# Two-layer GNN (mean aggregation, then edge attention) as one hand-synchronised Bass program with on-chip edge bucketing, gathered messages and one-hot matmul sums

A Trainium2 kernel in raw Bass, reviewed for correctness before it was run.

## The reference

~~~python
import numpy as np
import jax
import jax.numpy as jnp
def _softmax(x, axis=-1):
    return jax.nn.softmax(x, axis=axis)
def _gelu(x):
    return jax.nn.gelu(x, approximate=True)
def _silu(x):
    return jax.nn.silu(x)
def _sigmoid(x):
    return jax.nn.sigmoid(x)
def _layernorm(x, axis=-1, eps=1e-05):
    m = jnp.mean(x, axis=axis, keepdims=True)
    v = jnp.var(x, axis=axis, keepdims=True)
    return (x - m) / jnp.sqrt(v + eps)
def _scatter_add(tgt, idx, src, axis=0):
    return tgt.at[idx].add(src)
def _segment_sum(src, seg, n):
    return jax.ops.segment_sum(src, seg, n)
kernel_name = 'mk_gnn_preln_d2_gnn_r8_da5cb5'
def setup_inputs(seed: int=0):
    np.random.seed(seed)
    _w = jnp.asarray
    def _rec_inputs():
        import jax
        import jax.numpy as jnp
        _gk = jax.random.key(seed)
        x = -0.0001006 + 1 * jax.random.normal(jax.random.fold_in(_gk, 1), (6250, 96), jnp.float32)
        src = jax.random.randint(jax.random.fold_in(_gk, 2), (100000,), 0, 6250, jnp.int32)
        dst = jnp.minimum((6250 * jax.random.uniform(jax.random.fold_in(_gk, 3), (100000,)) ** 2.0).astype(jnp.int32), 49999)
        _o = jnp.argsort(dst, stable=True)
        src = src[_o]
        dst = dst[_o]
        return (x, src, dst)
    x, src, dst = _rec_inputs()
    def _L0_gnn_setup():
        import jax, jax.numpy as jnp
        import numpy as np
        N_NODES = 6250
        N_EDGES = 100000
        IN_FEATS = 96
        OUT_FEATS = 96
        EPS = 1e-08
        key = jax.random.key(seed)
        k1, k2, k3, k4, k5 = jax.random.split(key, 5)
        feat = jax.random.normal(k1, (N_NODES, IN_FEATS), dtype=jnp.float32)
        src = jax.random.randint(k2, (N_EDGES,), 0, N_NODES, dtype=jnp.int32)
        dst = jax.random.randint(k3, (N_EDGES,), 0, N_NODES, dtype=jnp.int32)
        edge_index = jnp.stack([src, dst], axis=0)
        gain = float(np.sqrt(2.0))
        bound = gain * float(np.sqrt(6.0 / (IN_FEATS + OUT_FEATS)))
        W_self = jax.random.uniform(k4, (OUT_FEATS, IN_FEATS), minval=-bound, maxval=bound, dtype=jnp.float32)
        W_neigh = jax.random.uniform(k5, (OUT_FEATS, IN_FEATS), minval=-bound, maxval=bound, dtype=jnp.float32)
        return {'feat': feat, 'edge_index': edge_index, 'W_self': W_self, 'W_neigh': W_neigh}
    _L0_gnn_all = _L0_gnn_setup()
    _L0_gnn_in = {k: v for k, v in _L0_gnn_all.items() if k in ('W_self', 'W_neigh')}
    del _L0_gnn_all
    def _L1_gnn_setup():
        import jax, jax.numpy as jnp
        import numpy as np
        N_NODES = 6250
        N_EDGES = 100000
        D_MODEL = 96
        HEADS = 4
        key = jax.random.key(seed)
        ks = jax.random.split(key, 6)
        scale = 1.0 / np.sqrt(D_MODEL)
        return {'embeds': jax.random.normal(ks[0], (N_NODES, D_MODEL), dtype=jnp.float32), 'qW': jax.random.normal(ks[1], (D_MODEL, D_MODEL), dtype=jnp.float32) * scale, 'kW': jax.random.normal(ks[2], (D_MODEL, D_MODEL), dtype=jnp.float32) * scale, 'vW': jax.random.normal(ks[3], (D_MODEL, D_MODEL), dtype=jnp.float32) * scale, 'rows': jax.random.randint(ks[4], (N_EDGES,), 0, N_NODES, dtype=jnp.int32), 'cols': jax.random.randint(ks[5], (N_EDGES,), 0, N_NODES, dtype=jnp.int32)}
    _L1_gnn_all = _L1_gnn_setup()
    _L1_gnn_in = {k: v for k, v in _L1_gnn_all.items() if k in ('qW', 'kW', 'vW')}
    del _L1_gnn_all
    return {'x': x, 'src': src, 'dst': dst, 'L0_gnn_W_self': _L0_gnn_in['W_self'], 'L0_gnn_W_neigh': _L0_gnn_in['W_neigh'], 'L1_gnn_qW': _L1_gnn_in['qW'], 'L1_gnn_kW': _L1_gnn_in['kW'], 'L1_gnn_vW': _L1_gnn_in['vW']}
def reference(x, src, dst, L0_gnn_W_self, L0_gnn_W_neigh, L1_gnn_qW, L1_gnn_kW, L1_gnn_vW):
    import jax
    import jax.numpy as jnp
    def _L0_gnn_ref(feat, edge_index, W_self, W_neigh):
        import jax, jax.numpy as jnp
        import numpy as np
        N_NODES = 6250
        N_EDGES = 100000
        IN_FEATS = 96
        OUT_FEATS = 96
        EPS = 1e-08
        src = edge_index[0]
        dst = edge_index[1]
        msgs = feat[src]
        neigh_sum = jax.ops.segment_sum(msgs, dst, num_segments=N_NODES)
        degs = jax.ops.segment_sum(jnp.ones((edge_index.shape[1],), jnp.float32), dst, num_segments=N_NODES)
        h_neigh = (neigh_sum + EPS) / (degs[:, None] + EPS)
        rst = feat @ W_self.T + h_neigh @ W_neigh.T
        return rst
    def _L1_gnn_ref(embeds, qW, kW, vW, rows, cols):
        import jax, jax.numpy as jnp
        import numpy as np
        N_NODES = 6250
        N_EDGES = 100000
        D_MODEL = 96
        HEADS = 4
        nvar, d = embeds.shape
        dh = d // HEADS
        e = rows.shape[0]
        q = (embeds[rows] @ qW).reshape(e, HEADS, dh)
        k = (embeds[cols] @ kW).reshape(e, HEADS, dh)
        v = (embeds[cols] @ vW).reshape(e, HEADS, dh)
        scores = jnp.clip(jnp.einsum('ehd,ehd->eh', q, k), -10.0, 10.0)
        exp_s = jnp.exp(scores)
        norms = jax.ops.segment_sum(exp_s, rows, num_segments=nvar)[rows]
        w = exp_s / (norms + 1e-08)
        res = jax.ops.segment_sum(w[:, :, None] * v, rows, num_segments=nvar).reshape(nvar, d)
        return embeds + res
    edge_index = jnp.stack([src, dst])
    h = jnp.maximum(_layernorm(x, axis=-1), 0.0)
    x = x + _L0_gnn_ref(h, edge_index, L0_gnn_W_self, L0_gnn_W_neigh)
    h = jnp.maximum(_layernorm(x, axis=-1), 0.0)
    x = x + _L1_gnn_ref(h, L1_gnn_qW, L1_gnn_kW, L1_gnn_vW, src, dst)
    return x
_drawn_inputs = setup_inputs
def setup_inputs(seed=0):
    import zlib
    import numpy as np
    out = dict(_drawn_inputs(seed))
    spreads = {}
    factors = {}
    for name, (base, spread) in spreads.items():
        noise = np.random.default_rng([zlib.crc32(name.encode()), seed]).standard_normal(out[name].shape)
        drawn = base * np.exp(spread * noise) if base else spread * noise
        out[name] = jnp.asarray(drawn.astype(out[name].dtype))
    for name, factor in factors.items():
        out[name] = (out[name] * factor).astype(out[name].dtype)
    return out
~~~

## The kernel

A first version; none has passed the check yet.

The program runs both graph layers in one launch. It sorts the edges by 128-node bucket on chip: counts, prefix sums and one-hot matmuls scatter a packed code into PSUM, and the code is decoded into an index list and a local-row list. Each layer then gathers source rows by indirect DMA through a four-slot ring, sums them with one-hot matmuls, and adds the result into a per-bucket accumulator in SBUF. Dense projections, layer norms and the attention softmax sit between these passes, with counted semaphores joining the five engines.

~~~python
import concourse.bass as bass
from concourse import mybir
from contextlib import ExitStack
P = 128
N_NODES = 6250
N_EDGES = 100000
D = 96
HEADS = 4
DH = D // HEADS
EPS_LN = 1e-5
EPS = 1e-8
NB = -(-N_NODES // P)
NPAD = NB * P
TAIL = N_NODES - (NB - 1) * P
BLK = -(-(-(-N_EDGES // P)) // P)
GT = 4
RAWT = -(-(-(-N_EDGES // P)) // GT) * GT
TILES = -(-((N_EDGES + NB * (P - 1)) // P) // GT) * GT
GROUPS = TILES // GT
CHUNKS = RAWT // GT
RING = 4
W0 = D + 1
W1 = D + HEADS
NT7 = 7
STEPS7 = NB // NT7
HALF = 512
assert NB % NT7 == 0 and GROUPS % RING == 0 and CHUNKS % RING == 0
def gnn_program(nc, x, src, dst, w_self, w_neigh, qw, kw, vw, h_table, kv_table, out):
    f32, i32, f16 = mybir.dt.float32, mybir.dt.int32, mybir.dt.float16
    ALU = mybir.AluOpType
    ACT = mybir.ActivationFunctionType
    X = mybir.AxisListType.X
    with ExitStack() as ctx:
        def sb(name, shape, dt):
            return ctx.enter_context(nc.sbuf_tensor(name, shape, dt))
        def sem(name):
            return ctx.enter_context(nc.semaphore(name))
        iota_part_i = sb("iota_part_i", [P, 1], i32)
        iota_h = sb("iota_h", [P, TILES], f16)
        iota_f = sb("iota_f", [P, P], f32)
        iota_part = sb("iota_part", [P, 1], f32)
        ident = sb("ident", [P, P], f32)
        before = sb("before", [P, P], f32)
        ones = sb("ones", [P, P], f32)
        ones_h = sb("ones_h", [P, 1], f16)
        eps_col = sb("eps_col", [P, 1], f32)
        zeros_h = sb("zeros_h", [P, P], f16)
        ones_row = sb("ones_row", [P, RAWT], f32)
        w_rows = sb("w_rows", [D, 2, D], f32)
        w_in = sb("w_in", [D, 2, D], f32)
        w_qkv = sb("w_qkv", [D, 3 * D], f32)
        edge = [sb("edge_src", [P, BLK * P], f32), sb("edge_dst", [P, BLK * P], f32)]
        ints = sb("ints", [P, TILES], i32)
        bucket = sb("bucket", [P, RAWT], f32)
        mask = sb("mask", [P, RAWT], f32)
        scan = sb("scan", [P, TILES], f32)
        position = sb("position", [P, RAWT], f32)
        cols = sb("cols", [P, RAWT, 4], f32)
        counts = sb("counts", [P, NB], f32)
        tiles_i = sb("tiles_i", [P, NB], i32)
        tiles_f = sb("tiles_f", [P, NB], f32)
        tiles_end = sb("tiles_end", [P, NB], f32)
        base = sb("base", [P, NB], f32)
        end_col = sb("end_col", [P, 1], f32)
        past_end = sb("past_end", [P, TILES], f16)
        tile_bucket = sb("tile_bucket", [1, TILES], i32)
        cols_stage = sb("cols_stage", [P, RING, GT, 4], f32)
        hot_tile = sb("hot_tile", [P, 2, GT, TILES], f16)
        hot_row = sb("hot_row", [P, 2, GT, 2, P], f16)
        other_idx = sb("other_idx", [P, TILES], i32)
        local = sb("local", [P, TILES], f32)
        xs = sb("xs", [P, NB, D], f32)
        h = sb("h", [P, NB, D], f32)
        work = sb("work", [P, NB, D], f32)
        q = sb("q", [P, NB, D], f32)
        stat = sb("stat", [P, NB], f32)
        stat2 = sb("stat2", [P, NB], f32)
        acc = sb("acc", [P, NB, W1], f32)
        rec = sb("rec", [P, NB, HEADS], f32)
        idx_stage = sb("idx_stage", [P, RING, GT], i32)
        loc_stage = sb("loc_stage", [P, RING, GT], f32)
        msg = sb("msg", [P, RING, GT, 2 * D], f32)
        one_col = sb("one_col", [P, 1], f32)
        hot = sb("hot", [P, RING, GT, P], f32)
        hot_t = sb("hot_t", [P, 2, GT, P], f32)
        prod = sb("prod", [P, GT, D], f32)
        score = sb("score", [P, 2, GT * HEADS], f32)
        weighted = sb("weighted", [P, 2, GT, W1], f32)
        node_t = sb("node_t", [D, 2, NT7, P], f32)
        spare = q[:, :, :].rearrange("p t f -> p (t f)")
        EDGES = 2 * BLK * P
        raw = spare[:, 0:EDGES].bitcast(i32).rearrange("p (k b e) -> p k b e", k=2, b=BLK)
        raw_f = spare[:, EDGES:2 * EDGES].rearrange("p (k b e) -> p k b e", k=2, b=BLK)
        iota_i = spare[:, 2 * EDGES:2 * EDGES + TILES].bitcast(i32)
        node_stage = hot[:, :, :, :].rearrange("p r g e -> p (r g e)")[:, 0:2 * NT7 * D].rearrange("p (k t f) -> p k t f", k=2, t=NT7)
        kv_stage = msg[:, :, :, :].rearrange("p r g f -> p (r g f)")[:, 0:4 * NT7 * D].rearrange("p (k t f) -> p k t f", k=2, t=NT7)
        psA = ctx.enter_context(nc.psum_tensor("psA", [P, 2 * HALF], f32))
        psB = ctx.enter_context(nc.psum_tensor("psB", [P, 2 * HALF], f32))
        psC = ctx.enter_context(nc.psum_tensor("psC", [P, 2 * HALF], f32))
        psD = ctx.enter_context(nc.psum_tensor("psD", [P, 2 * HALF], f32))
        s_raw_set = sem("s_raw_set")
        s_edges_in = sem("s_edges_in")
        s_x_set = sem("s_x_set")
        s_x_in = sem("s_x_in")
        s_w_in = sem("s_w_in")
        s_iota = sem("s_iota")
        s_const = sem("s_const")
        s_dve = sem("s_dve")
        s_raw_f = sem("s_raw_f")
        s_edge_t = sem("s_edge_t")
        s_edge = sem("s_edge")
        s_w_t = sem("s_w_t")
        s_w_ready = sem("s_w_ready")
        s_centred = sem("s_centred")
        s_squared = sem("s_squared")
        s_var = sem("s_var")
        s_sd = sem("s_sd")
        s_h = sem("s_h")
        s_h_table = sem("s_h_table")
        s_counts = sem("s_counts")
        s_totals = sem("s_totals")
        s_tiles_end = sem("s_tiles_end")
        s_end_t = sem("s_end_t")
        s_past_end = sem("s_past_end")
        s_tile_bucket = sem("s_tile_bucket")
        s_cols = sem("s_cols")
        s_cols_staged = sem("s_cols_staged")
        s_code = sem("s_code")
        s_hot_cols = sem("s_hot_cols")
        s_scattered = sem("s_scattered")
        s_lists = sem("s_lists")
        s_acc_clear = sem("s_acc_clear")
        s_staged = sem("s_staged")
        s_gathered = [sem(f"s_gathered{i}") for i in range(RING)]
        s_hot = sem("s_hot")
        s_summed = sem("s_summed")
        s_added = sem("s_added")
        s_neigh = sem("s_neigh")
        s_node_staged = sem("s_node_staged")
        s_node_t = sem("s_node_t")
        s_node_t_in = sem("s_node_t_in")
        s_dense = sem("s_dense")
        s_x1 = sem("s_x1")
        s_kv = sem("s_kv")
        s_q = sem("s_q")
        s_kv_table = sem("s_kv_table")
        s_hot_t = sem("s_hot_t")
        s_hot_t_in = sem("s_hot_t_in")
        s_q_edge = sem("s_q_edge")
        s_clipped = sem("s_clipped")
        s_exp = sem("s_exp")
        s_weighted = sem("s_weighted")
        s_out_ready = sem("s_out_ready")
        s_out = sem("s_out")
        block = ctx.enter_context(nc.Block())
        def wait(eng, semaphore, value):
            if not isinstance(value, int) or value > 0:
                eng.wait_ge(semaphore, value)
        def rounds(eng, count, unroll, step):
            for n in range(unroll):
                step(n, n)
            with eng.Fori(1, count // unroll) as i:
                for u in range(unroll):
                    step(i * unroll + u, u)
        DST, SRC = 0, 1
        HOT_BEFORE = [0, GROUPS]
        bank = lambda ps, k: ps[:, k * HALF:(k + 1) * HALF]
        @block.sync
        def _(sp):
            full = (BLK - 1) * P * P
            rows = (N_EDGES - full) // P
            rest = N_EDGES - full - rows * P
            sp.wait_ge(s_raw_set, 1)
            for k, e in enumerate((src, dst)):
                sp.dma_start(raw[:, k, 0:BLK - 1, :], e[0:full].rearrange("(b p e) -> p b e", p=P, e=P)).then_inc(s_edges_in, 16)
                sp.dma_start(raw[0:rows, k, BLK - 1, :], e[full:full + rows * P].rearrange("(p e) -> p e", e=P)).then_inc(s_edges_in, 16)
                sp.dma_start(raw[rows:rows + 1, k, BLK - 1, 0:rest], e[full + rows * P:N_EDGES].rearrange("(p e) -> p e", p=1)).then_inc(s_edges_in, 16)
            sp.wait_ge(s_x_set, 1)
            sp.dma_start(xs[:, 0:NB - 1, :], x[0:(NB - 1) * P, :].rearrange("(t p) f -> p t f", p=P)).then_inc(s_x_in, 16)
            sp.dma_start(xs[0:TAIL, NB - 1, :], x[(NB - 1) * P:N_NODES, :]).then_inc(s_x_in, 16)
            sp.dma_start(w_rows[:, 0, :], w_self).then_inc(s_w_in, 16)
            sp.dma_start(w_rows[:, 1, :], w_neigh).then_inc(s_w_in, 16)
            for k, w in enumerate((qw, kw, vw)):
                sp.dma_start(w_qkv[:, k * D:(k + 1) * D], w).then_inc(s_w_in, 16)
            sp.wait_ge(s_h, 1)
            sp.dma_start(h_table.rearrange("(t p) f -> p t f", p=P), h[:, :, :]).then_inc(s_h_table, 16)
            for i in range(STEPS7):
                sp.wait_ge(s_kv, i + 1)
                sp.dma_start(kv_table[i * NT7 * P:(i + 1) * NT7 * P, :].rearrange("(t p) f -> p t f", p=P), kv_stage[:, i % 2, :, :]).then_inc(s_kv_table, 16)
            sp.wait_ge(s_out_ready, 1)
            sp.dma_start(out[0:(NB - 1) * P, :].rearrange("(t p) f -> p t f", p=P), work[:, 0:NB - 1, :]).then_inc(s_out, 16)
            sp.dma_start(out[(NB - 1) * P:N_NODES, :], work[0:TAIL, NB - 1, :]).then_inc(s_out, 16)
            sp.wait_ge(s_h_table, 16)
            sp.wait_ge(s_kv_table, 16 * STEPS7)
            sp.wait_ge(s_out, 32)
        @block.gpsimd
        def _(pool):
            nc.gpsimd.iota(iota_part_i[:, :], [[0, 1]], base=0, channel_multiplier=1).then_inc(s_iota, 1)
            nc.gpsimd.iota(iota_i[:, :], [[1, TILES]], base=0, channel_multiplier=0).then_inc(s_iota, 1)
            def gather_group(table, width, u):
                for g in range(GT):
                    nc.gpsimd.indirect_dma_start(
                        msg[:, u, g, 0:width], None, table,
                        bass.IndirectOffsetOnAxis(ap=idx_stage[:, u, g:g + 1], axis=0)).then_inc(s_gathered[u], 16)
            staged = pool.alloc_register("staged_goal")
            def gather_all(layer, table, width):
                pool.reg_mov(staged, layer * GROUPS + 1)
                with pool.Fori(0, GROUPS // RING) as _i:
                    for u in range(RING):
                        pool.wait_ge(s_staged, staged)
                        pool.reg_add(staged, staged, 1)
                        gather_group(table, width, u)
            pool.wait_ge(s_h_table, 16)
            gather_all(0, h_table, D)
            pool.wait_ge(s_kv_table, 16 * STEPS7)
            gather_all(1, kv_table, 2 * D)
        @block.scalar
        def _(act):
            copy = lambda o, i: nc.scalar.activation(o, i, ACT.Copy)
            def layer_norm_part(k):
                act.wait_ge(s_centred, k + 1)
                nc.scalar.activation(h[:, :, :], work[:, :, :], ACT.Square).then_inc(s_squared, 1)
                act.wait_ge(s_var, k + 1)
                nc.scalar.activation(stat2[:, :], stat[:, :], ACT.Sqrt, bias=eps_col[:, :], scale=1.0 / D).then_inc(s_sd, 1)
            def bucketing_part(k):
                act.wait_ge(s_cols, k + 1)
                def stage_cols(m, u):
                    wait(act, s_hot_cols, k * CHUNKS + m - RING + 1)
                    nc.scalar.copy(cols_stage[:, u, :, :], cols[:, bass.ds(m * GT, GT), :]).then_inc(s_cols_staged, 1)
                rounds(act, CHUNKS, RING, stage_cols)
            def stage_lists(layer, n, u):
                nc.scalar.copy(loc_stage[:, u, :], local[:, bass.ds(n * GT, GT)])
                nc.scalar.copy(idx_stage[:, u, :], other_idx[:, bass.ds(n * GT, GT)]).then_inc(s_staged, 1)
            act.wait_ge(s_x_in, 32)
            act.wait_ge(s_const, 1)
            layer_norm_part(0)
            bucketing_part(DST)
            act.wait_ge(s_lists, 1)
            def stage_group_0(n, u):
                wait(act, s_summed, n - RING + 1)
                stage_lists(0, n, u)
            rounds(act, GROUPS, RING, stage_group_0)
            act.wait_ge(s_neigh, 1)
            for i in range(STEPS7):
                wait(act, s_node_t, i)
                nc.scalar.copy(node_stage[:, 0, :, :], h[:, i * NT7:(i + 1) * NT7, :])
                nc.scalar.copy(node_stage[:, 1, :, :], work[:, i * NT7:(i + 1) * NT7, :]).then_inc(s_node_staged, 1)
                act.wait_ge(s_node_t, i + 1)
                wait(act, s_dense, i)
                copy(node_t[:, 0, :, :], psA[0:D, 0:NT7 * P].rearrange("p (t e) -> p t e", t=NT7)).then_inc(s_node_t_in, 1)
            act.wait_ge(s_x1, STEPS7)
            layer_norm_part(1)
            act.wait_ge(s_h, 2)
            for i in range(STEPS7):
                wait(act, s_node_t, STEPS7 + i)
                nc.scalar.copy(node_stage[:, 0, :, :], h[:, i * NT7:(i + 1) * NT7, :]).then_inc(s_node_staged, 1)
                act.wait_ge(s_node_t, STEPS7 + i + 1)
                wait(act, s_dense, STEPS7 + i)
                copy(node_t[:, 0, :, :], psA[0:D, 0:NT7 * P].rearrange("p (t e) -> p t e", t=NT7)).then_inc(s_node_t_in, 1)
            bucketing_part(SRC)
            act.wait_ge(s_lists, 2)
            for n in range(RING):
                stage_lists(1, n, n)
            def attend_group(n, u, more=True):
                if more:
                    act.wait_ge(s_hot_t, n + 2)
                    wait(act, s_q_edge, n)
                    nc.scalar.copy(hot_t[:, (u + 1) % 2, :, :],
                                   bank(psA, (u + 1) % 2).rearrange("p (g e) -> p g e", g=GT)).then_inc(s_hot_t_in, 1)
                act.wait_ge(s_clipped, n + 1)
                wait(act, s_summed, GROUPS + n - 1)
                nc.scalar.activation(weighted[:, u % 2, :, D:W1],
                                     score[:, u % 2, :].rearrange("p (g h) -> p g h", g=GT), ACT.Exp).then_inc(s_exp, 1)
            act.wait_ge(s_hot_t, 1)
            nc.scalar.copy(hot_t[:, 0, :, :], bank(psA, 0).rearrange("p (g e) -> p g e", g=GT)).then_inc(s_hot_t_in, 1)
            def restage(n, u):
                act.wait_ge(s_weighted, n + 1)
                act.wait_ge(s_hot, GROUPS + n + 1)
                stage_lists(1, n + RING, u)
            for n in range(RING):
                attend_group(n, n)
                restage(n, n)
            with act.Fori(1, GROUPS // RING - 1) as i:
                for u in range(RING):
                    attend_group(i * RING + u, u)
                    restage(i * RING + u, u)
            for u in range(RING):
                attend_group(GROUPS - RING + u, u, more=u < RING - 1)
        @block.vector
        def _(dve):
            chain = [0]
            def link(ins):
                chain[0] = chain[0] + 1
                ins.then_inc(s_dve, 1)
                dve.wait_ge(s_dve, chain[0])
            V = nc.vector
            V.memset(raw[:, :, BLK - 1, :], -1).then_inc(s_raw_set, 1)
            V.memset(xs[:, NB - 1, :], 0.0).then_inc(s_x_set, 1)
            V.memset(ones[:, :], 1.0)
            V.memset(ones_row[:, :], 1.0)
            V.memset(ones_h[:, :], 1.0)
            V.memset(zeros_h[:, :], 0.0)
            V.memset(eps_col[:, :], EPS_LN)
            V.memset(msg[:, :, :, D:W0], 1.0)
            dve.wait_ge(s_iota, 2)
            link(V.tensor_copy(iota_part[:, :], iota_part_i[:, :]))
            link(V.tensor_copy(iota_f[:, :], iota_i[:, 0:P]))
            V.tensor_copy(iota_h[:, :], iota_i[:, :])
            V.tensor_scalar(before[:, :], iota_f[:, :], iota_part[:, :], None, ALU.is_gt)
            V.tensor_scalar(ident[:, :], iota_f[:, :], iota_part[:, :], None, ALU.is_equal).then_inc(s_const, 1)
            dve.wait_ge(s_edges_in, 96)
            V.tensor_copy(raw_f[:, :, :, :], raw[:, :, :, :]).then_inc(s_raw_f, 1)
            for k in range(2):
                dve.wait_ge(s_edge_t, k + 1)
                V.tensor_copy(edge[k][:, :], psB[:, 0:BLK * P] if k == 0 else psC[:, 0:BLK * P]).then_inc(s_edge, 1)
            dve.wait_ge(s_w_t, 1)
            V.tensor_copy(w_in[:, :, :], psD[0:D, 0:2 * D].rearrange("p (w f) -> p w f", w=2)).then_inc(s_w_ready, 1)
            dve.wait_ge(s_w_ready, 1)
            dve.wait_ge(s_edge, 2)
            bc = lambda ap, n: ap.unsqueeze(2).to_broadcast([P, NB, n])
            def layer_norm(k, source):
                link(V.tensor_reduce(stat[:, :], source[:, :, :], X, ALU.add))
                link(V.tensor_scalar(stat[:, :], stat[:, :], 1.0 / D, None, ALU.mult))
                V.tensor_tensor(work[:, :, :], source[:, :, :], bc(stat[:, :], D), ALU.subtract).then_inc(s_centred, 1)
                dve.wait_ge(s_squared, k + 1)
                V.tensor_reduce(stat[:, :], h[:, :, :], X, ALU.add).then_inc(s_var, 1)
                dve.wait_ge(s_sd, k + 1)
                link(V.reciprocal(stat[:, :], stat2[:, :]))
                link(V.tensor_tensor(work[:, :, :], work[:, :, :], bc(stat[:, :], D), ALU.mult))
                V.tensor_scalar(h[:, :, :], work[:, :, :], 0.0, None, ALU.max).then_inc(s_h, 1)
                dve.wait_ge(s_h, k + 1)
            def bucket_edges(k, key, other):
                keys, others = key[:, 0:RAWT], other[:, 0:RAWT]
                link(V.tensor_copy(ints[:, 0:RAWT], keys))
                link(V.tensor_scalar(ints[:, 0:RAWT], ints[:, 0:RAWT], 7, None, ALU.arith_shift_right))
                link(V.tensor_copy(bucket[:, :], ints[:, 0:RAWT]))
                link(V.tensor_copy(ints[:, 0:RAWT], others))
                link(V.tensor_scalar(ints[:, 0:RAWT], ints[:, 0:RAWT], 10, None, ALU.arith_shift_right))
                link(V.tensor_copy(mask[:, :], ints[:, 0:RAWT]))
                link(V.scalar_tensor_tensor(scan[:, 0:RAWT], mask[:, :], -1024.0, others, ALU.mult, ALU.add))
                link(V.tensor_scalar(cols[:, :, 3], scan[:, 0:RAWT], 1.0 / 1024.0, None, ALU.mult))
                link(V.scalar_tensor_tensor(scan[:, 0:RAWT], bucket[:, :], -128.0, keys, ALU.mult, ALU.add))
                link(V.tensor_scalar(scan[:, 0:RAWT], scan[:, 0:RAWT], 1.0, 8.0, ALU.add, ALU.mult))
                link(V.tensor_tensor(cols[:, :, 2], scan[:, 0:RAWT], mask[:, :], ALU.add))
                start = chain[0]
                with dve.Fori(0, NB) as b:
                    chain[0] = b * 1 + start
                    link(V.tensor_scalar(mask[:, :], bucket[:, :], iota_f[:, bass.ds(b, 1)], None, ALU.is_equal, ALU.add,
                                         accum_out=counts[:, bass.ds(b, 1)]))
                chain[0] = start + NB
                link(V.memset(position[:, :], 0.0))
                V.tensor_copy(tiles_f[:, :], counts[:, :]).then_inc(s_counts, 1)
                dve.wait_ge(s_totals, k + 1)
                link(V.tensor_scalar(tiles_i[:, :], psB[:, NB:2 * NB], P - 1.0, None, ALU.add))
                link(V.tensor_scalar(tiles_i[:, :], tiles_i[:, :], 7, None, ALU.arith_shift_right))
                link(V.tensor_copy(tiles_f[:, :], tiles_i[:, :]))
                V.tensor_tensor_scan(tiles_end[:, :], ones[:, 0:NB], tiles_f[:, :], 0.0, ALU.mult, ALU.add).then_inc(s_tiles_end, 1)
                dve.wait_ge(s_tiles_end, k + 1)
                link(V.tensor_tensor(base[:, :], tiles_end[:, :], tiles_f[:, :], ALU.subtract))
                link(V.scalar_tensor_tensor(base[:, :], base[:, :], float(P), psB[:, 0:NB], ALU.mult, ALU.add))
                dve.wait_ge(s_end_t, k + 1)
                link(V.tensor_copy(end_col[0:NB, :], psD[0:NB, 0:1]))
                V.tensor_scalar(past_end[0:NB, :], iota_h[0:NB, :], end_col[0:NB, :], None, ALU.is_ge).then_inc(s_past_end, 1)
                dve.wait_ge(s_tile_bucket, k + 1)
                V.tensor_scalar(tile_bucket[:, :], psC[0:1, 0:TILES], NB - 1.0, None, ALU.min)
                start = chain[0]
                with dve.Fori(0, NB) as b:
                    chain[0] = b * 4 + start
                    link(V.tensor_scalar(mask[:, :], bucket[:, :], iota_f[:, bass.ds(b, 1)], None, ALU.is_equal))
                    link(V.tensor_tensor_scan(scan[:, 0:RAWT], ones_row[:, :], mask[:, :], base[:, bass.ds(b, 1)], ALU.mult, ALU.add))
                    link(V.tensor_tensor(scan[:, 0:RAWT], scan[:, 0:RAWT], mask[:, :], ALU.mult))
                    link(V.tensor_tensor(position[:, :], position[:, :], scan[:, 0:RAWT], ALU.add))
                chain[0] = start + 4 * NB
                link(V.tensor_scalar(position[:, :], position[:, :], -1.0, None, ALU.add))
                link(V.tensor_copy(ints[:, 0:RAWT], position[:, :]))
                link(V.tensor_scalar(ints[:, 0:RAWT], ints[:, 0:RAWT], 7, None, ALU.arith_shift_right))
                link(V.tensor_copy(cols[:, :, 1], ints[:, 0:RAWT]))
                V.scalar_tensor_tensor(cols[:, :, 0], cols[:, :, 1], -128.0, position[:, :], ALU.mult, ALU.add).then_inc(s_cols, 1)
                def scatter_chunk(m, u):
                    dve.wait_ge(s_cols_staged, k * CHUNKS + 1 + m)
                    wait(dve, s_scattered, k * CHUNKS + m - 1)
                    for g in range(GT):
                        c = lambda j: cols_stage[:, u, g, j:j + 1]
                        V.tensor_scalar(hot_tile[:, u % 2, g, :], iota_h[:, :], c(1), None, ALU.is_equal)
                        V.tensor_scalar(hot_row[:, u % 2, g, 0, :], iota_h[:, 0:P], c(0), c(2), ALU.is_equal, ALU.mult)
                        last = V.tensor_scalar(hot_row[:, u % 2, g, 1, :], iota_h[:, 0:P], c(0), c(3), ALU.is_equal, ALU.mult)
                    last.then_inc(s_hot_cols, 1)
                rounds(dve, CHUNKS, RING, scatter_chunk)
                dve.wait_ge(s_code, k + 1)
                code = scan[:, :].bitcast(i32)
                link(V.tensor_scalar(code, psA[:, 0:TILES], 1024.0, None, ALU.mult))
                link(V.tensor_scalar(ints[:, :], code, 13, None, ALU.arith_shift_right))
                link(V.tensor_scalar(other_idx[:, :], code, 8191, None, ALU.bitwise_and))
                V.tensor_scalar(local[:, :], ints[:, :], -1.0, None, ALU.add).then_inc(s_lists, 1)
            def make_hot(layer, n, u):
                dve.wait_ge(s_staged, layer * GROUPS + 1 + n)
                for g in range(GT):
                    last = V.tensor_scalar(hot[:, u, g, :], iota_f[:, :], loc_stage[:, u, g:g + 1], None, ALU.is_equal)
                last.then_inc(s_hot, 1)
            bucket_regs = [dve.alloc_register(f"bucket{g}") for g in range(GT)]
            def add_group(layer, n, u, width, ps):
                for g in range(GT):
                    dve.reg_load(bucket_regs[g], tile_bucket[0:1, bass.ds(n * GT + g, 1)])
                dve.wait_ge(s_summed, layer * GROUPS + 1 + n)
                for g in range(GT):
                    b = dve.snap(bucket_regs[g], min_val=0, max_val=NB - 1)
                    sums = acc[:, bass.ds(b, 1), 0:width].rearrange("p a f -> p (a f)")
                    V.tensor_tensor(sums, sums, bank(ps, u % 2)[:, g * W1:g * W1 + width], ALU.add).then_inc(s_added, 1)
                    dve.wait_ge(s_added, layer * TILES + 1 + g + n * GT)
            dve.wait_ge(s_x_in, 32)
            layer_norm(0, xs)
            bucket_edges(DST, edge[1], edge[0])
            link(V.memset(acc[:, :, :], 0.0))
            dve.wait_ge(s_lists, 1)
            def sum_step(n, u):
                make_hot(0, n, u)
                add_group(0, n, u, W0, psB)
            rounds(dve, GROUPS, RING, sum_step)
            deg = acc[:, :, D:W0].rearrange("p t o -> p (t o)")
            link(V.tensor_scalar(stat[:, :], deg, EPS, None, ALU.add))
            link(V.reciprocal(stat[:, :], stat[:, :]))
            link(V.tensor_scalar(work[:, :, :], acc[:, :, 0:D], EPS, None, ALU.add))
            V.tensor_tensor(work[:, :, :], work[:, :, :], bc(stat[:, :], D), ALU.mult).then_inc(s_neigh, 1)
            PER = HALF // D
            for i in range(STEPS7):
                dve.wait_ge(s_node_t, i + 1)
                wait(dve, s_dense, i)
                V.tensor_copy(node_t[:, 1, :, :], psB[0:D, 0:NT7 * P].rearrange("p (t e) -> p t e", t=NT7)).then_inc(s_node_t_in, 1)
                dve.wait_ge(s_dense, i + 1)
                for k, (a, b) in enumerate(((0, PER), (PER, NT7))):
                    xt = xs[:, i * NT7 + a:i * NT7 + b, :]
                    last = V.tensor_tensor(xt, xt, bank(psC, k)[:, 0:(b - a) * D].rearrange("p (t f) -> p t f", f=D), ALU.add)
                last.then_inc(s_x1, 1)
            dve.wait_ge(s_x1, STEPS7)
            layer_norm(1, xs)
            for i in range(STEPS7):
                dve.wait_ge(s_dense, STEPS7 + i + 1)
                if i >= 2:
                    dve.wait_ge(s_kv_table, 16 * (i - 1))
                for k, (a, b) in enumerate(((0, PER), (PER, NT7))):
                    V.tensor_copy(q[:, i * NT7 + a:i * NT7 + b, :], bank(psB, k)[:, 0:(b - a) * D].rearrange("p (t f) -> p t f", f=D))
                for k in range(4):
                    a, b = 2 * k, min(2 * k + 2, NT7)
                    last = V.tensor_copy(kv_stage[:, i % 2, a:b, :], bank(psC if k < 2 else psD, k % 2)[:, 0:(b - a) * 2 * D].rearrange("p (t f) -> p t f", f=2 * D))
                last.then_inc(s_kv, 1)
            dve.wait_ge(s_kv, STEPS7)
            bucket_edges(SRC, edge[0], edge[1])
            link(V.memset(acc[:, :, :], 0.0))
            dve.wait_ge(s_lists, 2)
            make_hot(1, 0, 0)
            steps = [0]
            def attend_step(n, u, first=False, more=True):
                if more:
                    make_hot(1, n + 1, (u + 1) % RING)
                dve.wait_ge(s_q_edge, n + 1)
                dve.wait_ge(s_gathered[u], gathered(n, u))
                start = chain[0]
                link(V.tensor_tensor(prod[:, :, :], bank(psB, u % 2)[:, 0:GT * D].rearrange("p (g f) -> p g f", g=GT),
                                     msg[:, u, :, 0:D], ALU.mult))
                link(V.tensor_reduce(score[:, u % 2, :], prod[:, :, :].rearrange("p g (h d) -> p (g h) d", d=DH), X, ALU.add))
                V.tensor_scalar(score[:, u % 2, :], score[:, u % 2, :], -10.0, 10.0, ALU.max, ALU.min).then_inc(s_clipped, 1)
                if not first:
                    add_group(1, n - 1, u - 1, W1, psC)
                dve.wait_ge(s_exp, n + 1)
                for g in range(GT):
                    e = weighted[:, u % 2, g, D:W1]
                    last = V.tensor_tensor(weighted[:, u % 2, g, 0:D].rearrange("p (h d) -> p h d", h=HEADS),
                                           msg[:, u, g, D:2 * D].rearrange("p (h d) -> p h d", h=HEADS),
                                           e.unsqueeze(2).to_broadcast([P, HEADS, DH]), ALU.mult)
                last.then_inc(s_weighted, 1)
            per_step = 2
            def gathered(n, u):
                return 16 * GT * (GROUPS // RING) + 16 * GT * ((n - u) // RING + 1 if isinstance(n, int) else 0)
            before_loop = chain[0]
            for n in range(RING):
                attend_step(n, n, first=n == 0)
            rounds_in = 16 * GT * (GROUPS // RING)
            with dve.Fori(1, GROUPS // RING - 1) as i:
                gathered = lambda n, u: i * (16 * GT) + (rounds_in + 16 * GT)
                for u in range(RING):
                    chain[0] = i * (per_step * RING) + (before_loop + per_step * u)
                    attend_step(i * RING + u, u)
            chain[0] = before_loop + per_step * (GROUPS - RING)
            gathered = lambda n, u: 2 * rounds_in
            for u in range(RING):
                attend_step(GROUPS - RING + u, u, more=u < RING - 1)
            add_group(1, GROUPS - 1, RING - 1, W1, psC)
            link(V.tensor_scalar(rec[:, :, :], acc[:, :, D:W1], EPS, None, ALU.add))
            link(V.reciprocal(rec[:, :, :], rec[:, :, :]))
            link(V.tensor_tensor(xs[:, :, :], xs[:, :, :], h[:, :, :], ALU.add))
            for hd in range(HEADS):
                V.tensor_tensor(work[:, :, hd * DH:(hd + 1) * DH], acc[:, :, hd * DH:(hd + 1) * DH],
                                rec[:, :, hd:hd + 1].to_broadcast([P, NB, DH]), ALU.mult).then_inc(s_dve, 1)
            chain[0] += HEADS
            dve.wait_ge(s_dve, chain[0])
            V.tensor_tensor(work[:, :, :], work[:, :, :], xs[:, :, :], ALU.add).then_inc(s_out_ready, 1)
        @block.tensor
        def _(pe):
            mm = nc.tensor.matmul
            pe.wait_ge(s_const, 1)
            pe.wait_ge(s_raw_f, 1)
            for k, ps in ((0, psB), (1, psC)):
                for b in range(BLK):
                    last = nc.tensor.transpose(ps[:, b * P:(b + 1) * P], raw_f[:, k, b, :], ident[:, :])
                last.then_inc(s_edge_t, 1)
            pe.wait_ge(s_w_in, 80)
            for k in range(2):
                last = nc.tensor.transpose(psD[0:D, k * D:(k + 1) * D], w_rows[:, k, :], ident[0:D, 0:D])
            last.then_inc(s_w_t, 1)
            def bucketing_part(k):
                pe.wait_ge(s_counts, k + 1)
                pe.wait_ge(s_edge, 2)
                mm(psB[:, 0:NB], before[:, :], counts[:, :], start=True, stop=True)
                mm(psB[:, NB:2 * NB], ones[:, :], counts[:, :], start=True, stop=True).then_inc(s_totals, 1)
                pe.wait_ge(s_tiles_end, k + 1)
                mm(psD[0:NB, 0:1], tiles_end[0:1, :], ones[0:1, 0:1], start=True, stop=True).then_inc(s_end_t, 1)
                pe.wait_ge(s_past_end, k + 1)
                mm(psC[0:1, 0:HALF], ones_h[0:NB, :], past_end[0:NB, 0:HALF], start=True, stop=True)
                mm(psC[0:1, HALF:TILES], ones_h[0:NB, :], past_end[0:NB, HALF:TILES], start=True, stop=True).then_inc(s_tile_bucket, 1)
                wait(pe, s_node_t_in, k * 3 * STEPS7)
                for lo, hi in ((0, HALF), (HALF, TILES)):
                    mm(psA[:, lo:hi], zeros_h[:, :], iota_h[:, lo:hi], start=True, stop=False)
                def scatter_chunk(m, u):
                    pe.wait_ge(s_hot_cols, k * CHUNKS + 1 + m)
                    for g in range(GT):
                        for part in range(2):
                            for lo, hi in ((0, HALF), (HALF, TILES)):
                                last = mm(psA[:, lo:hi], hot_row[:, u % 2, g, part, :], hot_tile[:, u % 2, g, lo:hi],
                                          start=False, stop=False)
                    last.then_inc(s_scattered, 1)
                rounds(pe, CHUNKS, RING, scatter_chunk)
                for lo, hi in ((0, HALF), (HALF, TILES)):
                    last = mm(psA[:, lo:hi], zeros_h[:, :], iota_h[:, lo:hi], start=False, stop=True)
                last.then_inc(s_code, 1)
            bucketing_part(DST)
            def sum_group(n, u):
                pe.wait_ge(s_hot, n + 1)
                pe.wait_ge(s_gathered[u], gathered(n, u))
                wait(pe, s_added, (n - 1) * GT)
                for g in range(GT):
                    last = mm(bank(psB, u % 2)[:, g * W1:g * W1 + W0], hot[:, u, g, :], msg[:, u, g, 0:W0], start=True, stop=True)
                last.then_inc(s_summed, 1)
            gathered = lambda n, u: 16 * GT
            for n in range(RING):
                sum_group(n, n)
            with pe.Fori(1, GROUPS // RING) as i:
                gathered = lambda n, u: i * (16 * GT) + 16 * GT
                for u in range(RING):
                    sum_group(i * RING + u, u)
            pe.wait_ge(s_w_ready, 1)
            PER = HALF // D
            for i in range(STEPS7):
                pe.wait_ge(s_node_staged, i + 1)
                wait(pe, s_node_t_in, 2 * i)
                for k, ps in ((0, psA), (1, psB)):
                    for t in range(NT7):
                        last = nc.tensor.transpose(ps[0:D, t * P:(t + 1) * P], node_stage[:, k, t, :], ident[:, :])
                last.then_inc(s_node_t, 1)
                pe.wait_ge(s_node_t_in, 2 * (i + 1))
                wait(pe, s_x1, i)
                for t in range(NT7):
                    o = bank(psC, t // PER)[:, (t % PER) * D:(t % PER + 1) * D]
                    mm(o, node_t[:, 0, t, :], w_in[:, 0, :], start=True, stop=False)
                    last = mm(o, node_t[:, 1, t, :], w_in[:, 1, :], start=False, stop=True)
                last.then_inc(s_dense, 1)
            for i in range(STEPS7):
                pe.wait_ge(s_node_staged, STEPS7 + i + 1)
                for t in range(NT7):
                    last = nc.tensor.transpose(psA[0:D, t * P:(t + 1) * P], node_stage[:, 0, t, :], ident[:, :])
                last.then_inc(s_node_t, 1)
                pe.wait_ge(s_node_t_in, 2 * STEPS7 + i + 1)
                wait(pe, s_kv, i)
                for t in range(NT7):
                    mm(bank(psB, t // PER)[:, (t % PER) * D:(t % PER + 1) * D], node_t[:, 0, t, :], w_qkv[:, 0:D], start=True, stop=True)
                    last = mm(bank(psC if t < 4 else psD, t // 2 % 2)[:, (t % 2) * 2 * D:(t % 2 + 1) * 2 * D], node_t[:, 0, t, :],
                              w_qkv[:, D:3 * D], start=True, stop=True)
                last.then_inc(s_dense, 1)
            bucketing_part(SRC)
            q_regs = [pe.alloc_register(f"q_bucket{g}") for g in range(GT)]
            def transpose_hot(n, u):
                pe.wait_ge(s_hot, GROUPS + 1 + n)
                wait(pe, s_hot_t_in, n - 1)
                for g in range(GT):
                    last = nc.tensor.transpose(bank(psA, u % 2)[:, g * P:(g + 1) * P], hot[:, u, g, :], ident[:, :])
                last.then_inc(s_hot_t, 1)
            def q_of_edges(n, u):
                for g in range(GT):
                    pe.reg_load(q_regs[g], tile_bucket[0:1, bass.ds(n * GT + g, 1)])
                pe.wait_ge(s_hot_t_in, n + 1)
                wait(pe, s_clipped, n - 1)
                for g in range(GT):
                    b = pe.snap(q_regs[g], min_val=0, max_val=NB - 1)
                    last = mm(bank(psB, u % 2)[:, g * D:(g + 1) * D], hot_t[:, u % 2, g, :],
                              q[:, bass.ds(b, 1), :].rearrange("p a f -> p (a f)"), start=True, stop=True)
                last.then_inc(s_q_edge, 1)
            def sum_weighted(n, u):
                pe.wait_ge(s_weighted, n + 1)
                wait(pe, s_added, n * GT - GT + TILES)
                for g in range(GT):
                    last = mm(bank(psC, u % 2)[:, g * W1:(g + 1) * W1], hot[:, u, g, :], weighted[:, u % 2, g, :], start=True, stop=True)
                last.then_inc(s_summed, 1)
            pe.wait_ge(s_lists, 2)
            transpose_hot(0, 0)
            q_of_edges(0, 0)
            def attend_step(n, u, more=True):
                if more:
                    transpose_hot(n + 1, (u + 1) % RING)
                    q_of_edges(n + 1, (u + 1) % RING)
                sum_weighted(n, u)
            for n in range(RING):
                attend_step(n, n)
            with pe.Fori(1, GROUPS // RING - 1) as i:
                for u in range(RING):
                    attend_step(i * RING + u, u)
            for u in range(RING):
                attend_step(GROUPS - RING + u, u, more=u < RING - 1)
def kernel(x, src, dst, L0_gnn_W_self, L0_gnn_W_neigh, L1_gnn_qW, L1_gnn_kW, L1_gnn_vW):
    import numpy as np
    import concourse.bacc as bacc
    from concourse.bass_utils import run_bass_kernel_spmd
    nc = bacc.Bacc("TRN2", target_bir_lowering=False, num_devices=1)
    given = dict(x=x, src=src, dst=dst, w_self=L0_gnn_W_self, w_neigh=L0_gnn_W_neigh, qw=L1_gnn_qW, kw=L1_gnn_kW, vw=L1_gnn_vW)
    arrays, args = {}, []
    for name, a in given.items():
        a = np.ascontiguousarray(a)
        arrays["in_" + name] = a
        args.append(nc.dram_tensor("in_" + name, a.shape, mybir.dt.from_np(a.dtype), kind="ExternalInput").ap())
    h_table = nc.dram_tensor("h_table", (NPAD, D), mybir.dt.float32, kind="Internal").ap()
    kv_table = nc.dram_tensor("kv_table", (NPAD, 2 * D), mybir.dt.float32, kind="Internal").ap()
    out = nc.dram_tensor("out", (N_NODES, D), mybir.dt.float32, kind="ExternalOutput").ap()
    gnn_program(nc, *args, h_table, kv_table, out)
    r = run_bass_kernel_spmd(nc, [arrays], core_ids=[0])
    return r.results[0]["out"]
~~~

## The check

The check is the build for the chip, then a run in the instruction-level simulator with its race detector on. The run must end, and the outputs must be finite and agree with the reference within bounds. The ways it can end:

A. it passes
B. a data race: two accesses to the same memory (SBUF, PSUM or DRAM) that nothing orders, a PSUM bank conflict among them
C. a semaphore race: a wait that different increments can meet, or an increment or clear that is not ordered with a wait and can change what the wait sees
D. deadlock or hang: instructions wait on each other for ever, whether the build finds the cycle, the simulator stops, or the run times out
E. NaN or inf turns up in an output or on the way
F. wrong values: finite, but they differ from the reference by more than the check allows
G. a read of memory that was never written or still holds another tile's data, or an access out of bounds
H. the build refuses the kernel: no space, an operand or instruction that the hardware rules do not allow, or a check of the builder such as low-precision accumulation
I. the chip stops the program with an error

## The review, before the run

Sizes: NB=49, RAWT=784, CHUNKS=196, TILES=832, GROUPS=208, 52 ring rounds. The bucket padding bound gives at most 829 tiles, so 832 suffices.

**Space.** The SBUF tensors add to about 208.7 kB per partition. The Trainium skill's SBUF page leaves about 208 KiB (212,992 bytes), so they fit with roughly 4 kB spare. PSUM is four two-bank tensors, all eight banks. Every matmul output stays in one bank: `t*P` splits at 512, five 96-wide blocks take 480 columns, two 192-wide blocks take 384.

**Aliases.** `raw`, `raw_f` and `iota_i` lie in `q`, whose first write comes after layer 0. `node_stage` lies in `hot`, written after `s_neigh` and dead before `make_hot(1, ...)`. `kv_stage` lies in `msg`; layer-1 gathers wait for all 112 counts of `s_kv_table`. All safe.

**Bucketing.** Part 0 is at most 1031 and part 1 is low/1024, both exact in fp16. Their sum needs 21 bits, exact in fp32. Pads get position -1, so their `hot_tile` row is zero; empty slots decode to index 0, local -1. `hot_tile` slots wait for `k * CHUNKS + m - 1`, and chunk m-2 is the previous user. `cols_stage` waits for `m - RING + 1`. Safe.

**Layer 0.** Staging group n waits for `s_summed` at n-3, which covers `idx_stage`, `loc_stage` and `msg`. PSUM reuse waits for `(n - 1) * GT` adds. Each gather slot has its own semaphore, and the next round cannot issue until its 64 counts are consumed. Safe.

**Dense steps.** In phase one `s_node_t_in` takes one increment each from ACT and DVE per step. PE waits for the full 2(i+1) before either can run ahead. Phase two reaches 21, matching `k * 3 * STEPS7`. Safe.

**Attention.** `hot_t`, `score`, `weighted` and the psA, psB and psC banks alternate by two, and each wait covers group n-2. `hot` slot n+1 is free because `add_group(n-2)` already waited for its sum. `restage` waits for both `s_weighted` and `s_hot`. PE issues the transpose and q matmul for n+1 before summing n, so no cycle forms. The `chain` arithmetic is two links per step, correct at loop entry and exit. The last gather wait is 6656 = 2·64·52.

**Same-engine DVE dependences.** Each read of a just-written tile has a `link`, or a self-wait such as `s_tiles_end`, `s_h` or `s_added`.

**Initialisation and numerics.** Tail rows of `xs` and `raw` are set before their DMAs; msg column 96 is preset to one. Degree, softmax and final residual formulas match the reference.

**Least trusted place.** The two-buffer write-back of `kv_stage`:
`sp.dma_start(kv_table[...], kv_stage[:, i % 2, :, :]).then_inc(s_kv_table, 16)`
against, on DVE, `dve.wait_ge(s_kv_table, 16 * (i - 1))`.

At i=2 DVE needs DMA 0 to have finished reading buffer 0, and waits for 16. DVE has already raised `s_kv` to 2, so SP may have issued DMA 1 as well. Nothing on SP waits for DMA 0 first: that loop waits only on `s_kv`. Up to 32 increments are therefore possible before the wait, and 16 can come from DMA 1 or from a mix. The same holds for i=3 to 6: i transfers may be issued while the wait asks for i-1.

The Trainium skill's "DMA: Bandwidth & Descriptors" says completion is not FIFO per issuing engine and asks for one semaphore per in-flight slot. The gathers follow that through `s_gathered[u]`; this write-back does not. Other multi-DMA waits (96, 32, 80, 112) ask for the whole total. If the detector treats transfers of one queue as ordered, this place passes.

**Builder risk.** Size-1 merges such as `"p t o -> p (t o)"` on a strided slice, and `accum_out` with no second scalar, rest on API behaviour not visible here.

Chances: A 0.29, B 0.08, C 0.45, D 0.03, E 0.01, F 0.04, G 0.02, H 0.07, I 0.01.

Forecast: C

## The result

The version failed with a semaphore race.

~~~text
SemaphoreRace: DVE (I-1585) waits for semaphore $148 s_kv_table >= 16, which can be met by SP (I-70) (incremented it to 16) and also by SP (I-72) (incremented it to 32): on hardware the wait may pass after either.
~~~

## The repair

A later version passed the same check. Against the failing version:

~~~diff
--- before.py
+++ after.py
@@ -143,7 +143,7 @@
         s_x1 = sem("s_x1")
         s_kv = sem("s_kv")
         s_q = sem("s_q")
-        s_kv_table = sem("s_kv_table")
+        s_kv_table = [sem(f"s_kv_table{i}") for i in range(2)]
         s_hot_t = sem("s_hot_t")
         s_hot_t_in = sem("s_hot_t_in")
         s_q_edge = sem("s_q_edge")
@@ -186,12 +186,13 @@
             sp.dma_start(h_table.rearrange("(t p) f -> p t f", p=P), h[:, :, :]).then_inc(s_h_table, 16)
             for i in range(STEPS7):
                 sp.wait_ge(s_kv, i + 1)
-                sp.dma_start(kv_table[i * NT7 * P:(i + 1) * NT7 * P, :].rearrange("(t p) f -> p t f", p=P), kv_stage[:, i % 2, :, :]).then_inc(s_kv_table, 16)
+                sp.dma_start(kv_table[i * NT7 * P:(i + 1) * NT7 * P, :].rearrange("(t p) f -> p t f", p=P), kv_stage[:, i % 2, :, :]).then_inc(s_kv_table[i % 2], 16)
             sp.wait_ge(s_out_ready, 1)
             sp.dma_start(out[0:(NB - 1) * P, :].rearrange("(t p) f -> p t f", p=P), work[:, 0:NB - 1, :]).then_inc(s_out, 16)
             sp.dma_start(out[(NB - 1) * P:N_NODES, :], work[0:TAIL, NB - 1, :]).then_inc(s_out, 16)
             sp.wait_ge(s_h_table, 16)
-            sp.wait_ge(s_kv_table, 16 * STEPS7)
+            for j in range(2):
+                sp.wait_ge(s_kv_table[j], 16 * len(range(j, STEPS7, 2)))
             sp.wait_ge(s_out, 32)
         @block.gpsimd
         def _(pool):
@@ -212,7 +213,8 @@
                         gather_group(table, width, u)
             pool.wait_ge(s_h_table, 16)
             gather_all(0, h_table, D)
-            pool.wait_ge(s_kv_table, 16 * STEPS7)
+            for j in range(2):
+                pool.wait_ge(s_kv_table[j], 16 * len(range(j, STEPS7, 2)))
             gather_all(1, kv_table, 2 * D)
         @block.scalar
         def _(act):
@@ -436,7 +438,7 @@
             for i in range(STEPS7):
                 dve.wait_ge(s_dense, STEPS7 + i + 1)
                 if i >= 2:
-                    dve.wait_ge(s_kv_table, 16 * (i - 1))
+                    dve.wait_ge(s_kv_table[i % 2], 16 * (i // 2))
                 for k, (a, b) in enumerate(((0, PER), (PER, NT7))):
                     V.tensor_copy(q[:, i * NT7 + a:i * NT7 + b, :], bank(psB, k)[:, 0:(b - a) * D].rearrange("p (t f) -> p t f", f=D))
                 for k in range(4):
~~~

## Why

**The fault.** One counter served two buffers whose transfers can be in flight together. SP writes back step i with

`sp.wait_ge(s_kv, i + 1)`
`sp.dma_start(kv_table[...], kv_stage[:, i % 2, :, :]).then_inc(s_kv_table, 16)`

(first argument shortened). DVE guards the reuse of a `kv_stage` slot with

`if i >= 2:`
`    dve.wait_ge(s_kv_table, 16 * (i - 1))`

The bound assumes that the first i-1 completions counted are those of transfers 0 to i-2. Nothing enforces that, because SP's loop waits only on `s_kv`. It has no wait of its own on `s_kv_table`.

**The arithmetic.** The loop is unrolled Python, and only the trip i=2 gives `16 * (i - 1)` = 16, so the reported wait belongs to that trip. Before it, DVE has issued `last.then_inc(s_kv, 1)` for i=0 and i=1. The wait on `s_dense` in front of it also implies that PE has seen `s_kv` at 2.

SP may therefore already have issued transfers 0 and 1, worth 32 increments. DVE wants transfer 0, which reads slot 0, but a total of 16 does not identify it. This is the message: `s_kv_table >= 16` "can be met by SP (I-70) (incremented it to 16) and also by SP (I-72) (incremented it to 32)". By code order those two are the first two transfers of the loop.

Trips 3 to 6 have the same shape. At trip i, transfers 0 to i-1 may be issued, 16·i increments, while DVE asks for 16·(i-1). The tool stopped at the first; that the others would be reported is arithmetic, not run.

**The repair.** It makes `s_kv_table` a list of two. SP increments `s_kv_table[i % 2]`, and DVE waits with

`dve.wait_ge(s_kv_table[i % 2], 16 * (i // 2))`

At i=2 this asks slot 0 for 16. Only transfer 0 can have incremented that semaphore, since transfer 2 needs `s_kv >= 3`, which DVE raises later in the same trip. At i=3 slot 1 must reach 16, from transfer 1 alone. At i=4 slot 0 must reach 32, from transfers 0 and 2. At each wait the bound equals everything that can have been issued on that semaphore. The ordering is real, so this cures the race and does not merely silence the check.

The final waits on SP and Pool become `16 * len(range(j, STEPS7, 2))`, that is 64 and 48, together the old 112. The old waits for `16 * STEPS7` were sound, because they asked for the whole total. They changed only because the semaphore was split. No line of the diff is unrelated.

**Not settled.** The run shows an ambiguous wait. It does not show that `kv_stage` was overwritten too early or that any output was wrong. Another repair would make SP wait for `16 * i` on the single semaphore before transfer i, at the cost of overlap (not run).

## On a chip

It could do harm: the Trainium skill's "DMA: Bandwidth & Descriptors" says that the engines of one transfer finish independently and that two transfers in flight on one semaphore can fill each other's count. Some engines could have finished both transfers while another still reads slot 0 for transfer 0; DVE could then overwrite that slot, and the part of `kv_table` that this engine had not yet copied could receive step 2's data in place of step 0's. Whether the timing of this kernel ever allows it is not shown.

## The review in hindsight

The forecast was right, and it named the reported wait. The deciding step was to count what could have been issued rather than what the bound intended: "DVE has already raised `s_kv` to 2, so SP may have issued DMA 1 as well. Nothing on SP waits for DMA 0 first". From there "Up to 32 increments are therefore possible before the wait" is the tool's message in other words. Comparing this write-back with the per-slot `s_gathered[u]` in the same file, and separating it from waits that ask for a whole total, kept the finding to one place.

One detail is loose. The review says "16 can come from DMA 1 or from a mix". The first half agrees with the tool's message, which counts either transfer's increment as able to meet the wait. On the chip, the skill page it cites says that an engine's semaphore write lands only after that engine's earlier writes. Both transfers have 128 partitions outermost, so both use all 16 engines, and each engine consumes its descriptors in ring order. The mix is then the real danger there, and a full 16 from DMA 1 alone is not expected.

## What to carry to other kernels

For every wait on a DMA semaphore, count the increments that may already have been issued by then. If that number exceeds the bound and nothing makes the later transfers wait for the earlier ones, the wait does not say which transfer finished. For a multi-buffered transfer, one semaphore per in-flight slot is the cure used here; check as well that the slot's next transfer is issued only after the wait for the previous one. For a wait that asks for the full total, check that no further transfer on that semaphore can have been issued by then, unless something makes it wait for the earlier ones.
